# A change to a kernel

A Trainium2 kernel in raw Bass. Each change is traced through the code before it is run; then its result is given, and at the end why.

## The inputs

From the reference program:

~~~python
kernel_name = 'mk_rec_standalone_d1_rec_r8_c40a51'
_drawn_inputs = setup_inputs
def setup_inputs(seed: int=0):
    np.random.seed(seed)
    _w = jnp.asarray
    def _rec_inputs():
        import jax
        import jax.numpy as jnp
        _rk = jax.random.key(seed)
        r_wfts = jax.random.uniform(jax.random.fold_in(_rk, 1), (1024, 5120), jnp.float32, 0.0, 1)
        r_bfts = jax.random.uniform(jax.random.fold_in(_rk, 2), (1024, 5120), jnp.float32, 0.0, 1)
        r_stm = jax.random.uniform(jax.random.fold_in(_rk, 3), (1024, 1), jnp.float32, 0.0, 0.999707)
        return (r_wfts, r_bfts, r_stm)
    r_wfts, r_bfts, r_stm = _rec_inputs()
    def _L0_rec_setup():
        import jax, jax.numpy as jnp
        import numpy as np
        NUM_FEATURES = 5120
        key = jax.random.key(seed)
        ks = jax.random.split(key, 9)
        B = 512
        wfts = jax.random.uniform(ks[0], (B, NUM_FEATURES), dtype=jnp.float32)
        bfts = jax.random.uniform(ks[1], (B, NUM_FEATURES), dtype=jnp.float32)
        stm = jax.random.uniform(ks[2], (B, 1), dtype=jnp.float32)
        s_ft = 1.0 / np.sqrt(NUM_FEATURES)
        ft_w = jax.random.uniform(ks[3], (4, NUM_FEATURES), jnp.float32, -s_ft, s_ft)
        ft_b = jax.random.uniform(ks[4], (4,), jnp.float32, -s_ft, s_ft)
        s1 = 1.0 / np.sqrt(8.0)
        l1_w = jax.random.uniform(ks[5], (8, 8), jnp.float32, -s1, s1)
        l1_b = jax.random.uniform(ks[6], (8,), jnp.float32, -s1, s1)
        l2_w = jax.random.uniform(ks[7], (1, 8), jnp.float32, -s1, s1)
        l2_b = jax.random.uniform(ks[8], (1,), jnp.float32, -s1, s1)
        return {'wfts': wfts, 'bfts': bfts, 'stm': stm, 'ft_w': ft_w, 'ft_b': ft_b, 'l1_w': l1_w, 'l1_b': l1_b, 'l2_w': l2_w, 'l2_b': l2_b}
    _L0_rec_all = _L0_rec_setup()
    _L0_rec_in = {k: v for k, v in _L0_rec_all.items() if k in ('ft_w', 'ft_b', 'l1_w', 'l1_b', 'l2_w', 'l2_b')}
    del _L0_rec_all
    return {'r_wfts': r_wfts, 'r_bfts': r_bfts, 'r_stm': r_stm, 'L0_rec_ft_w': _L0_rec_in['ft_w'], 'L0_rec_ft_b': _L0_rec_in['ft_b'], 'L0_rec_l1_w': _L0_rec_in['l1_w'], 'L0_rec_l1_b': _L0_rec_in['l1_b'], 'L0_rec_l2_w': _L0_rec_in['l2_w'], 'L0_rec_l2_b': _L0_rec_in['l2_b']}
def setup_inputs(seed=0):
    import zlib
    import numpy as np
    out = dict(_drawn_inputs(seed))
    spreads = {}
    factors = {'r_stm': 3.029, 'L0_rec_ft_b': 59.301}
    for name, (base, spread) in spreads.items():
        noise = np.random.default_rng([zlib.crc32(name.encode()), seed]).standard_normal(out[name].shape)
        drawn = base * np.exp(spread * noise) if base else spread * noise
        out[name] = jnp.asarray(drawn.astype(out[name].dtype))
    for name, factor in factors.items():
        out[name] = (out[name] * factor).astype(out[name].dtype)
    return out
~~~

## The kernel

This version passes the check below.

~~~python
from contextlib import ExitStack
import numpy as np
import concourse.bass as bass
from concourse import mybir
from concourse.alu_op_type import AluOpType as ALU
F32 = mybir.dt.float32
P = 128
Q = 32
NQ = P // Q
ROWS, FEATURES = 1024, 5120
TILES = ROWS // P
OUT1 = 4
HID = 2 * OUT1
N = TILES * Q
CHUNKS = 8
UNIT_F = FEATURES // CHUNKS
BLOCKS = UNIT_F // Q
SIDES = 2
HALF_T = TILES // 2
STEP_CHUNKS = 2
STEP_UNITS = STEP_CHUNKS * SIDES
STEPS = CHUNKS // STEP_CHUNKS
UNITS = CHUNKS * SIDES
T_SLOTS = 2
TAIL = [(0, 8, 0, TILES), (8, 4, 0, TILES), (12, 4, 0, TILES), (16, 4, 0, HALF_T), (16, 4, HALF_T, HALF_T)]
GROUPS = NQ
GN = N // GROUPS
PAIRS = GROUPS * NQ
C_SEL, C_MASK, C_OFF, C_REST, C_L2W, C_L2B, C_END = np.cumsum([0, Q, PAIRS, 1, 1, 1, 1]).tolist()
R_SIGN, R_EYE, R_L1W, R_STM, R_FTB, R_L1B, R_END = np.cumsum([0, P, HID, P, N, Q, P]).tolist()
def lay_out_parameters(stm, ft_b, l1_w, l1_b, l2_w, l2_b):
    p = np.arange(P)
    second = p % HID >= OUT1
    cols = np.zeros((P, C_END), np.float32)
    cols[p, C_SEL + p % Q] = 1
    cols[p, C_MASK + p // HID] = 1
    cols[:, C_OFF] = second
    cols[:, C_REST] = ~second
    cols[:, C_L2W] = np.tile(l2_w[0], PAIRS)
    cols[:, C_L2B] = l2_b[0]
    rows = np.zeros((HID, R_END), np.float32)
    rows[p % Q // HID, R_SIGN + p] = np.where(second, -1, 1)
    rows[np.arange(HID), R_EYE + np.arange(HID)] = 1
    rows[:, R_L1W:R_L1W + P] = np.tile(l1_w, (1, PAIRS))
    rows[:NQ, R_STM:R_STM + N] = stm.reshape(TILES, NQ, Q).transpose(1, 0, 2).reshape(NQ, N)
    rows[0, R_FTB:R_FTB + Q] = np.tile(ft_b, Q // OUT1)
    rows[0, R_L1B:R_L1B + P] = np.tile(l1_b, PAIRS)
    return cols, rows
def evaluate(nc, wfts, bfts, ft_w, param_cols, param_rows, out):
    feats = [x.rearrange("(t p) f -> p t f", p=P) for x in (wfts, bfts)]
    with ExitStack() as ctx:
        def sb(name, shape):
            return ctx.enter_context(nc.sbuf_tensor(name, shape, F32))
        def ps(name, shape):
            return ctx.enter_context(nc.psum_tensor(name, shape, F32))
        def sem(name):
            return ctx.enter_context(nc.semaphore(name))
        raw = [sb(f"raw{u}", [P, TILES, UNIT_F]) for u in range(STEP_UNITS)]
        turned = [sb(f"turned{t}", [P, BLOCKS, TILES, Q]) for t in range(T_SLOTS)]
        w_rows = sb("w_rows", [Q, BLOCKS, Q])
        w_cols = sb("w_cols", [Q, BLOCKS, CHUNKS, OUT1])
        w_diag = [sb(f"w_diag{s}", [P, BLOCKS, NQ, 2, OUT1]) for s in range(STEP_CHUNKS)]
        cols = sb("cols", [P, C_END])
        rows = sb("rows", [HID, R_END])
        zero_row = sb("zero_row", [1, Q])
        one_row = sb("one_row", [1, N])
        mix = [sb(f"mix{s}", [P, N]) for s in range(SIDES)]
        l1_diag = sb("l1_diag", [P, PAIRS, HID])
        l2_diag = sb("l2_diag", [P, PAIRS])
        mixed = [sb(f"mixed{s}", [P, N]) for s in range(SIDES)]
        x1 = sb("x1", [P, GN])
        x2 = sb("x2", [P, GN])
        y_out = sb("y_out", [PAIRS, GN])
        acc = [ps(f"acc{s}", [P, 512]) for s in range(SIDES)]
        p_stm = ps("p_stm", [P, 512])
        p_l1w = ps("p_l1w", [P, 512])
        p_x1 = ps("p_x1", [P, 512])
        p_x2 = ps("p_x2", [P, 512])
        p_y = ps("p_y", [P, 512])
        loaded = [sem(f"loaded{h}") for h in range(2 * STEP_UNITS)]
        tail_loaded = [sem(f"tail_loaded{i}") for i in range(len(TAIL))]
        w_in = sem("w_in")
        rows_in = sem("rows_in")
        cols_in = sem("cols_in")
        rows_set = sem("rows_set")
        diag_zeroed = sem("diag_zeroed")
        w_turned = sem("w_turned")
        w_ready = sem("w_ready")
        halves_turned = sem("halves_turned")
        t_free = sem("t_free")
        b_summed = sem("b_summed")
        stm_spread = sem("stm_spread")
        l1_turned = sem("l1_turned")
        mix_ready = sem("mix_ready")
        l1_ready = sem("l1_ready")
        l2_ready = sem("l2_ready")
        w_mixed = sem("w_mixed")
        b_mixed = sem("b_mixed")
        x1_sum = sem("x1_sum")
        x1_ready = sem("x1_ready")
        x2_sum = sem("x2_sum")
        x2_ready = sem("x2_ready")
        y_sum = sem("y_sum")
        y_ready = sem("y_ready")
        stored = sem("stored")
        block = ctx.enter_context(nc.Block())
        @block.sync
        def _(sp):
            def load(step, u, first, blocks, tile, tiles):
                side, chunk = u // STEP_CHUNKS, step * STEP_CHUNKS + u % STEP_CHUNKS
                return sp.dma_start(raw[u][:, tile:tile + tiles, first * Q:(first + blocks) * Q],
                                    feats[side][:, tile:tile + tiles, bass.ds(chunk * UNIT_F + first * Q, blocks * Q)])
            def load_half(step, h):
                load(step, h // 2, 0, BLOCKS, h % 2 * HALF_T, HALF_T).then_inc(loaded[h], 16)
            for h in range(2 * STEP_UNITS):
                load_half(0, h)
                if h == 0:
                    sp.dma_start(w_rows[:].rearrange("p b f -> p (b f)"),
                                 ft_w.rearrange("o (c f) -> c o f", c=CHUNKS)).then_inc(w_in, 16)
                    sp.dma_start(rows[:], param_rows).then_inc(rows_in, 16)
                    sp.dma_start(cols[:], param_cols).then_inc(cols_in, 16)
            with sp.Fori(1, STEPS - 1) as step:
                for h in range(2 * STEP_UNITS):
                    sp.wait_ge(halves_turned, step * (2 * STEP_UNITS) + (h + 1 - 2 * STEP_UNITS))
                    load_half(step, h)
            turned_before = 2 * STEP_UNITS * (STEPS - 2)
            for h in range(2 * (STEP_UNITS - 1)):
                sp.wait_ge(halves_turned, turned_before + h + 1)
                load_half(STEPS - 1, h)
            sp.wait_ge(halves_turned, turned_before + 2 * STEP_UNITS)
            for i, piece in enumerate(TAIL):
                load(STEPS - 1, STEP_UNITS - 1, *piece).then_inc(tail_loaded[i], 16)
            sp.wait_ge(y_ready, 1)
            sp.dma_start(out.rearrange("(a b r) o -> b a (r o)", a=TILES // GROUPS, r=Q),
                         y_out[:].rearrange("b (a r) -> b a r", r=Q)).then_inc(stored, 16)
            sp.wait_ge(stored, 16)
        @block.gpsimd
        def _(pool):
            nc.gpsimd.memset(zero_row[:], 0.0).then_inc(rows_set, 1)
            nc.gpsimd.memset(one_row[:], 1.0).then_inc(rows_set, 1)
            for s in range(STEP_CHUNKS):
                nc.gpsimd.memset(w_diag[s][:], 0.0).then_inc(diag_zeroed, 1)
        @block.scalar
        def _(act):
            def lay_out(chunk, s):
                for q in range(NQ):
                    for twice in range(2):
                        last = nc.scalar.copy(w_diag[s][q * Q:(q + 1) * Q, :, q, twice, :],
                                              w_cols[:, :, bass.ds(chunk, 1), :].rearrange("p b a o -> p b (a o)"))
                    last.then_inc(w_ready, 1)
            act.wait_ge(diag_zeroed, STEP_CHUNKS)
            act.wait_ge(w_turned, 1)
            for s in range(STEP_CHUNKS):
                lay_out(s, s)
            with act.Fori(1, STEPS) as step:
                for s in range(STEP_CHUNKS):
                    act.wait_ge(t_free, step * STEP_UNITS + (T_SLOTS + STEP_CHUNKS + s + 1 - STEP_UNITS))
                    lay_out(step * STEP_CHUNKS + s, s)
        @block.vector
        def _(dve):
            dve.wait_ge(w_in, 16)
            nc.vector.transpose(w_cols[:].rearrange("p b c o -> p (b c o)"),
                                w_rows[:].rearrange("p b f -> p (b f)")).then_inc(w_turned, 1)
            dve.wait_ge(cols_in, 16)
            dve.wait_ge(stm_spread, 1)
            nc.vector.tensor_scalar(mix[0][:], p_stm[:, 0:N], cols[:, C_OFF:C_OFF + 1], None,
                                    ALU.add).then_inc(mix_ready, 1)
            nc.vector.tensor_scalar(mix[1][:], p_stm[:, 0:N], -1.0, cols[:, C_REST:C_REST + 1],
                                    ALU.mult, ALU.add).then_inc(mix_ready, 1)
            mask = cols[:, C_MASK:C_MASK + PAIRS]
            dve.wait_ge(l1_turned, 1)
            nc.vector.tensor_tensor(l1_diag[:], mask.rearrange("p (g a) -> p g a", a=1).broadcast_to([P, PAIRS, HID]),
                                    p_l1w[:, 0:HID].rearrange("p (a h) -> p a h", a=1).broadcast_to([P, PAIRS, HID]),
                                    ALU.mult).then_inc(l1_ready, 1)
            nc.vector.tensor_scalar(l2_diag[:], mask, cols[:, C_L2W:C_L2W + 1], None, ALU.mult).then_inc(l2_ready, 1)
            def turn(u, first, blocks, tile, tiles):
                src = raw[u][:, tile:tile + tiles, first * Q:(first + blocks) * Q]
                dst = turned[u % T_SLOTS][:, first:first + blocks, tile:tile + tiles]
                return nc.vector.transpose(dst.rearrange("p b t r -> p t b r"),
                                           src.rearrange("p t (b f) -> p t b f", f=Q))
            def turn_unit(step, u):
                dve.wait_ge(t_free, step * STEP_UNITS + (u + 1))
                for half in range(2):
                    dve.wait_ge(loaded[2 * u + half], step * 16 + 16)
                    turn(u, 0, BLOCKS, half * HALF_T, HALF_T).then_inc(halves_turned, 1)
            with dve.Fori(0, STEPS - 1) as step:
                for u in range(STEP_UNITS):
                    turn_unit(step, u)
            for u in range(STEP_UNITS - 1):
                turn_unit(STEPS - 1, u)
            dve.wait_ge(t_free, T_SLOTS + UNITS - STEP_CHUNKS)
            dve.wait_ge(mix_ready, 2)
            nc.vector.tensor_tensor(mixed[0][:], acc[0][:, 0:N], mix[0][:], ALU.mult).then_inc(w_mixed, 1)
            dve.wait_ge(t_free, UNITS)
            for i, piece in enumerate(TAIL):
                dve.wait_ge(tail_loaded[i], 16)
                turn(STEP_UNITS - 1, *piece).then_inc(halves_turned, 1)
            dve.wait_ge(b_summed, 1)
            nc.vector.tensor_tensor(mixed[1][:], acc[1][:, 0:N], mix[1][:], ALU.mult).then_inc(b_mixed, 1)
            dve.wait_ge(x1_sum, 1)
            nc.vector.tensor_scalar(x1[:], p_x1[:, 0:GN], 0.0, 1.0, ALU.max, ALU.min).then_inc(x1_ready, 1)
            dve.wait_ge(x2_sum, 1)
            nc.vector.tensor_scalar(x2[:], p_x2[:, 0:GN], 0.0, 1.0, ALU.max, ALU.min).then_inc(x2_ready, 1)
            dve.wait_ge(y_sum, 1)
            nc.vector.tensor_scalar(y_out[:], p_y[0:PAIRS, 0:GN], cols[0:PAIRS, C_L2B:C_L2B + 1], None, ALU.add).then_inc(y_ready, 1)
        @block.tensor
        def _(pe):
            pe.wait_ge(rows_set, 2)
            pe.wait_ge(rows_in, 16)
            for side in range(SIDES):
                for j in range(NQ):
                    bias = nc.tensor.matmul(acc[side][j * Q:(j + 1) * Q, 0:N], rows[0:1, R_FTB:R_FTB + Q] if j == 0 else zero_row[:],
                                            one_row[:], start=True, stop=False)
                    if side == SIDES - 1 and j < T_SLOTS:
                        bias.then_inc(t_free, 1)
            nc.tensor.matmul(p_stm[:, 0:N], rows[0:NQ, R_SIGN:R_SIGN + P], rows[0:NQ, R_STM:R_STM + N],
                             start=True, stop=True).then_inc(stm_spread, 1)
            nc.tensor.matmul(p_l1w[:, 0:HID], rows[:, R_L1W:R_L1W + P], rows[:, R_EYE:R_EYE + HID],
                             start=True, stop=True).then_inc(l1_turned, 1)
            nc.tensor.matmul(p_x2[:, 0:GN], rows[0:1, R_L1B:R_L1B + P], one_row[:, 0:GN], start=True, stop=False)
            def multiply(u, first, blocks, tile, tiles, stop=False):
                side, s = u // STEP_CHUNKS, u % STEP_CHUNKS
                for b in range(first, first + blocks):
                    j = b % NQ
                    last = nc.tensor.matmul(
                        acc[side][j * Q:(j + 1) * Q, tile * Q:(tile + tiles) * Q],
                        w_diag[s][:, b].rearrange("p q a o -> p (q a o)"),
                        turned[u % T_SLOTS][:, b, tile:tile + tiles].rearrange("p t r -> p (t r)"),
                        start=False, stop=stop and b >= BLOCKS - NQ)
                return last
            def multiply_unit(step, u, stop=False):
                if u < STEP_CHUNKS:
                    pe.wait_ge(w_ready, step * (NQ * STEP_CHUNKS) + NQ * (u + 1))
                pe.wait_ge(halves_turned, step * (2 * STEP_UNITS) + 2 * (u + 1))
                multiply(u, 0, BLOCKS, 0, TILES, stop).then_inc(t_free, 1)
            with pe.Fori(0, STEPS - 1) as step:
                for u in range(STEP_UNITS):
                    multiply_unit(step, u)
            for u in range(STEP_UNITS - 1):
                multiply_unit(STEPS - 1, u, stop=u == STEP_CHUNKS - 1)
            def add_groups(side):
                for g in range(GROUPS):
                    last = nc.tensor.matmul(p_x1[g * Q:(g + 1) * Q, 0:GN], cols[:, C_SEL:C_SEL + Q],
                                            mixed[side][:].rearrange("p (a g r) -> p g a r", g=GROUPS, r=Q)[:, g], start=side == 0, stop=side == 1)
                return last
            pe.wait_ge(w_mixed, 1)
            pe.wait_ge(cols_in, 16)
            add_groups(0)
            for i, piece in enumerate(TAIL):
                pe.wait_ge(halves_turned, 2 * (UNITS - 1) + i + 1)
                last = multiply(STEP_UNITS - 1, *piece, stop=i == len(TAIL) - 1)
            last.then_inc(b_summed, 1)
            pe.wait_ge(b_mixed, 1)
            add_groups(1).then_inc(x1_sum, 1)
            pe.wait_ge(l1_ready, 1)
            pe.wait_ge(x1_ready, 1)
            nc.tensor.matmul(p_x2[:, 0:GN], l1_diag[:].rearrange("p g h -> p (g h)"), x1[:],
                             start=False, stop=True).then_inc(x2_sum, 1)
            pe.wait_ge(l2_ready, 1)
            pe.wait_ge(x2_ready, 1)
            nc.tensor.matmul(p_y[0:PAIRS, 0:GN], l2_diag[:], x2[:], start=True, stop=True).then_inc(y_sum, 1)
def kernel(r_wfts, r_bfts, r_stm, L0_rec_ft_w, L0_rec_ft_b, L0_rec_l1_w, L0_rec_l1_b, L0_rec_l2_w, L0_rec_l2_b):
    import concourse.bacc as bacc
    from concourse.bass_utils import run_bass_kernel_spmd
    nc = bacc.Bacc("TRN2", target_bir_lowering=False, num_devices=1)
    small = [np.asarray(x) for x in (r_stm, L0_rec_ft_b, L0_rec_l1_w, L0_rec_l1_b, L0_rec_l2_w, L0_rec_l2_b)]
    cols, rows = lay_out_parameters(*small)
    arrays = {"wfts": np.asarray(r_wfts), "bfts": np.asarray(r_bfts), "ft_w": np.asarray(L0_rec_ft_w),
              "param_cols": cols, "param_rows": rows}
    args = [nc.dram_tensor(name, a.shape, mybir.dt.from_np(a.dtype), kind="ExternalInput").ap()
            for name, a in arrays.items()]
    out = nc.dram_tensor("out", (ROWS, 1), F32, kind="ExternalOutput").ap()
    evaluate(nc, *args, out)
    return run_bass_kernel_spmd(nc, [arrays], core_ids=[0]).results[0]["out"]
~~~

## The check

Each version is built for the chip and then run in the instruction-level simulator with its race detector on. The run must end, and the outputs must be finite and agree with the reference within bounds. A version can fail by a data race, a semaphore race, a deadlock, NaN or inf, wrong values, a read of memory that it has not written, or a refusal by the build. The simulator fills memory that was never written with NaN and refuses most reads of bytes that still belong to an earlier tile.

## Change 1, to the kernel above

~~~diff
--- before.py
+++ after.py
@@ -22,7 +22,10 @@
 STEPS = CHUNKS // STEP_CHUNKS
 UNITS = CHUNKS * SIDES
 T_SLOTS = 2
-TAIL = [(0, 8, 0, TILES), (8, 4, 0, TILES), (12, 4, 0, TILES), (16, 4, 0, HALF_T), (16, 4, HALF_T, HALF_T)]
+TAIL = ([(2, first, blocks, 0, TILES) for first, blocks in ((0, 10), (10, 5), (15, 5))]
+        + [(3, first, 4, 0, TILES) for first in (0, 4, 8, 12)]
+        + [(3, 16, 4, tile, tiles) for tile, tiles in ((0, 4), (4, 2), (6, 2))])
+LATE = TAIL[-1][3] * Q
 GROUPS = NQ
 GN = N // GROUPS
 PAIRS = GROUPS * NQ
@@ -124,12 +127,12 @@
                     sp.wait_ge(halves_turned, step * (2 * STEP_UNITS) + (h + 1 - 2 * STEP_UNITS))
                     load_half(step, h)
             turned_before = 2 * STEP_UNITS * (STEPS - 2)
-            for h in range(2 * (STEP_UNITS - 1)):
+            for h in range(2 * STEP_CHUNKS):
                 sp.wait_ge(halves_turned, turned_before + h + 1)
                 load_half(STEPS - 1, h)
-            sp.wait_ge(halves_turned, turned_before + 2 * STEP_UNITS)
             for i, piece in enumerate(TAIL):
-                load(STEPS - 1, STEP_UNITS - 1, *piece).then_inc(tail_loaded[i], 16)
+                sp.wait_ge(halves_turned, turned_before + 2 * (piece[0] + 1))
+                load(STEPS - 1, *piece).then_inc(tail_loaded[i], 16)
             sp.wait_ge(y_ready, 1)
             sp.dma_start(out.rearrange("(a b r) o -> b a (r o)", a=TILES // GROUPS, r=Q),
                          y_out[:].rearrange("b (a r) -> b a r", r=Q)).then_inc(stored, 16)
@@ -186,17 +189,20 @@
             with dve.Fori(0, STEPS - 1) as step:
                 for u in range(STEP_UNITS):
                     turn_unit(step, u)
-            for u in range(STEP_UNITS - 1):
+            for u in range(STEP_CHUNKS):
                 turn_unit(STEPS - 1, u)
-            dve.wait_ge(t_free, T_SLOTS + UNITS - STEP_CHUNKS)
-            dve.wait_ge(mix_ready, 2)
-            nc.vector.tensor_tensor(mixed[0][:], acc[0][:, 0:N], mix[0][:], ALU.mult).then_inc(w_mixed, 1)
-            dve.wait_ge(t_free, UNITS)
-            for i, piece in enumerate(TAIL):
+            for i, (u, *part) in enumerate(TAIL):
+                dve.wait_ge(t_free, STEP_UNITS * (STEPS - 1) + u + 1)
+                if i == 1:
+                    dve.wait_ge(t_free, T_SLOTS + UNITS - STEP_CHUNKS)
+                    dve.wait_ge(mix_ready, 2)
+                    nc.vector.tensor_tensor(mixed[0][:], acc[0][:, 0:N], mix[0][:], ALU.mult).then_inc(w_mixed, 1)
                 dve.wait_ge(tail_loaded[i], 16)
-                turn(STEP_UNITS - 1, *piece).then_inc(halves_turned, 1)
-            dve.wait_ge(b_summed, 1)
-            nc.vector.tensor_tensor(mixed[1][:], acc[1][:, 0:N], mix[1][:], ALU.mult).then_inc(b_mixed, 1)
+                turn(u, *part).then_inc(halves_turned, 1)
+            for lot, (start, end) in enumerate(((0, LATE), (LATE, N))):
+                dve.wait_ge(b_summed, lot + 1)
+                nc.vector.tensor_tensor(mixed[1][:, start:end], acc[1][:, start:end], mix[1][:, start:end],
+                                        ALU.mult).then_inc(b_mixed, 1)
             dve.wait_ge(x1_sum, 1)
             nc.vector.tensor_scalar(x1[:], p_x1[:, 0:GN], 0.0, 1.0, ALU.max, ALU.min).then_inc(x1_ready, 1)
             dve.wait_ge(x2_sum, 1)
@@ -236,21 +242,23 @@
             with pe.Fori(0, STEPS - 1) as step:
                 for u in range(STEP_UNITS):
                     multiply_unit(step, u)
-            for u in range(STEP_UNITS - 1):
+            for u in range(STEP_CHUNKS):
                 multiply_unit(STEPS - 1, u, stop=u == STEP_CHUNKS - 1)
             def add_groups(side):
                 for g in range(GROUPS):
                     last = nc.tensor.matmul(p_x1[g * Q:(g + 1) * Q, 0:GN], cols[:, C_SEL:C_SEL + Q],
                                             mixed[side][:].rearrange("p (a g r) -> p g a r", g=GROUPS, r=Q)[:, g], start=side == 0, stop=side == 1)
                 return last
-            pe.wait_ge(w_mixed, 1)
-            pe.wait_ge(cols_in, 16)
-            add_groups(0)
             for i, piece in enumerate(TAIL):
-                pe.wait_ge(halves_turned, 2 * (UNITS - 1) + i + 1)
-                last = multiply(STEP_UNITS - 1, *piece, stop=i == len(TAIL) - 1)
-            last.then_inc(b_summed, 1)
-            pe.wait_ge(b_mixed, 1)
+                if i == 3:
+                    pe.wait_ge(w_mixed, 1)
+                    pe.wait_ge(cols_in, 16)
+                    add_groups(0)
+                pe.wait_ge(halves_turned, 2 * (UNITS - STEP_CHUNKS) + i + 1)
+                last = multiply(*piece, stop=i == len(TAIL) - 1)
+                if i >= len(TAIL) - 2:
+                    last.then_inc(b_summed, 1)
+            pe.wait_ge(b_mixed, 2)
             add_groups(1).then_inc(x1_sum, 1)
             pe.wait_ge(l1_ready, 1)
             pe.wait_ge(x1_ready, 1)
~~~

### Trace

1. Hunks in order.
 - `TAIL` grows to ten pieces that carry the unit: three for unit 2, four for unit 3, three more for unit 3's last four blocks. `LATE = TAIL[-1][3] * Q` = 6 * 32 = 192.
 - SP: only four halves of the last step use `loaded`. The rest go through `tail_loaded[0..9]` after a wait on `halves_turned`.
 - DVE: two `turn_unit` calls in the last step. The tail covers units 2 and 3, with the `mixed[0]` product at i == 1. `mixed[1]` is made in two lots, columns 0:192 and 192:256, behind `b_summed` 1 and 2.
 - PE: two `multiply_unit` calls in the last step. The tail runs ten pieces, with `add_groups(0)` at i == 3, `b_summed` raised at i = 8 and i = 9, and a wait for `b_mixed` 2.

2. Constants: STEPS 4, STEP_UNITS 4, UNITS 16, BLOCKS 20, TILES 8, Q 32, N 256. Unit 2 covers blocks 0-9, 10-14 and 15-19 over all tiles. Unit 3 covers blocks 0-15 over all tiles, then 16-19 over tiles 0-3, 4-5 and 6-7. Every block and tile is met once. `load(STEPS - 1, *piece)`, `turn(u, *part)` and `multiply(*piece, ...)` each receive (u, first, blocks, tile, tiles) in their own order.

3. Could a tail load overwrite `raw` before it is turned? `turned_before` = 8 * 2 = 16. Piece u = 2 waits for 22 and u = 3 for 24. Step 2 raises `halves_turned` from 16 to 24, with unit 2's second half at 22 and unit 3's at 24. The wait `turned_before + 2 * (piece[0] + 1)` closes it. For the four ordinary halves, h = 0 waits for 17 and h = 3 for 20, as required.

4. Could `turned` be overwritten early? `t_free` starts with two bias increments. Loop units 0..11 bring it to 14, and last-step units 12 and 13 to 16. Unit 14 waits for 4 * 3 + 2 + 1 = 15, so unit 12 is done with slot 0. Unit 15 waits for 16, so unit 13 is done with slot 1. A middle trip, step 1 u = 2, waits for 7 and means units 0..4 are done; slot 0's last user was unit 4. No wait needs more than 16, the new final value.

5. Removed waits: `dve.wait_ge(t_free, UNITS)` was 16 and reappears as the u = 3 value. ACT in step 3 waits for 13 and 14, covering units 10 and 11, the last step-2 readers of `w_diag[0]` and `w_diag[1]`. Nothing rewrites `w_diag` afterwards, so the tail multiplies read chunks 6 and 7 correctly. PE met `w_ready` in units 12 and 13.

6. PE counts: the last ordinary turn leaves `halves_turned` at 28. The tail waits for 28 + i + 1, that is 29 at i = 0, 33 at i = 4 and 38 at i = 9; DVE raises one per piece. Matches exactly.

7. Can DVE and PE block each other? DVE at i == 1 needs `t_free` 16, from unit 13, which needs only `halves_turned` 28. PE at i == 3 needs `w_mixed`, issued by DVE at i == 1, before the turns for i = 1..3. DVE waits on `b_summed` only after all ten turns. No cycle exists.

8. `mixed[0]` reads `acc[0]` after `t_free` 16, when units 12 and 13, the last w-side writers, are complete. PE meanwhile writes `acc[1]`, another 2 KiB bank. Ordered, and in separate banks.

9. Are columns 0:192 of `acc[1]` final at `b_summed` 1? Its increment is on i = 8's last matmul, and the Trainium skill on TensorE says matmuls complete in program order. Tiles 0-5 then have all blocks, so the values are final. `stop` is missing there, but `last_mm` has no observable effect on hardware. Numerically, the lots are right.

10. What runs beside the first lot? After i = 8, PE needs only `pe.wait_ge(halves_turned, 38)` for i = 9. That increment comes from DVE's tenth turn, which DVE issues before its `b_summed` wait. DVE's first lot needs only `b_summed` 1. So i = 9's four matmuls and `acc[1][:, 0:192]`'s read have the same predecessors, and neither waits for the other.

11. Which memory do they touch? `acc[1]` is `ps("acc1", [P, 512])` in F32: 2048 bytes per partition, one whole bank. Piece i = 9 has b = 16..19, so j = 0..3: PE writes all four quadrants at columns 192:256. DVE reads columns 0:192 on all 128 partitions. The bytes are disjoint, but bank and quadrants are shared. Does disjointness excuse it? The Trainium skill on PSUM says a TensorE write and a VectorE access in one bank × quadrant at once collide even at disjoint columns, with wrong data for the reader, and that guarding must be by bank × quadrant rather than by address.

12. Might another line order them? `b_mixed` is awaited by PE only after i = 9. `b_summed` 2 is awaited by DVE only after the first lot. `tail_loaded[9]` precedes the tenth turn, hence both. Nothing separates them. In the old code the single `dve.wait_ge(b_summed, 1)` followed the last multiply, so this overlap is new. The second lot waits for 2 and has no PE write beside it.

13. The rest: `mixed[1]` lots are disjoint and PE waits for `b_mixed` 2. Semaphores number 8 + 10 + 24 = 42. SBUF and PSUM shapes are unchanged. Transposes remain in 32 × 32 blocks, and the smallest matmul has 64 columns. The product slices have equal shapes, with one PSUM input.

14. Weighing: loads, slots, counts and sums hold. The one fault is the early lot, DVE reading bank `acc[1]` while PE may write it in piece 9. The overlap is likely by design, since both become ready around the end of piece 8. The residual doubt is whether the detector counts disjoint columns of a bank; the check names bank conflicts as races. The forecast is a data race on PSUM.

Verdict before the run: it fails with a data race (chance of passing: 20 in 100).

### Result

The version failed with a data race.

~~~text
PsumBankConflict: PSUM bank conflict (core 0): PE WRITE(acc1) and the earlier DVE READ(acc1) both use PSUM bank 1, partitions 0-31, and nothing orders them: the earlier instruction is DVE instruction #45 and engine PE is only synchronized with DVE instructions through #44.
Prior Instruction I-322 : DVE TensorTensor wait:S[b_summed]>=1 out=[dt.float32@mixed1_set:[[256, 128], [1, 192]]] in=[dt.float32@acc1_set:[[512, 128], [1, 192]], dt.float32@mix1_set:[[256, 128], [1, 192]]] op=AluOpType.mult  update:S[b_mixed]++1
Current Instruction I-553 :  PE Matmult wait:S[halves_turned]>=38 out=[dt.float32@acc1_set+192:[[512, 32], [1, 64]]] in=[dt.float32@turned1_set+4288:[[5120, 128], [1, 64]], dt.float32@w_diag1_set+512:[[640, 128], [1, 32]]] start_tensor_calc=False stop_tensor_calc=True tile_size=(128, 32) tile_position=(0, 0) 
~~~

## Trying a fix

Steps 10 to 12 found it: I-322 is the first lot, DVE #45, and I-553 the first matmul of piece 9, synchronized only through #44, the tenth turn. Issuing that lot before the tenth turn puts the read behind the existing `halves_turned` 38 wait and keeps both lots.

~~~diff
--- before.py
+++ after.py
@@ -192,4 +192,8 @@
             for u in range(STEP_CHUNKS):
                 turn_unit(STEPS - 1, u)
+            def mix_lot(lot, start, end):
+                dve.wait_ge(b_summed, lot)
+                nc.vector.tensor_tensor(mixed[1][:, start:end], acc[1][:, start:end], mix[1][:, start:end],
+                                        ALU.mult).then_inc(b_mixed, 1)
             for i, (u, *part) in enumerate(TAIL):
                 dve.wait_ge(t_free, STEP_UNITS * (STEPS - 1) + u + 1)
@@ -198,10 +202,9 @@
                     dve.wait_ge(mix_ready, 2)
                     nc.vector.tensor_tensor(mixed[0][:], acc[0][:, 0:N], mix[0][:], ALU.mult).then_inc(w_mixed, 1)
+                if i == len(TAIL) - 1:
+                    mix_lot(1, 0, LATE)
                 dve.wait_ge(tail_loaded[i], 16)
                 turn(u, *part).then_inc(halves_turned, 1)
-            for lot, (start, end) in enumerate(((0, LATE), (LATE, N))):
-                dve.wait_ge(b_summed, lot + 1)
-                nc.vector.tensor_tensor(mixed[1][:, start:end], acc[1][:, start:end], mix[1][:, start:end],
-                                        ALU.mult).then_inc(b_mixed, 1)
+            mix_lot(2, LATE, N)
             dve.wait_ge(x1_sum, 1)
             nc.vector.tensor_scalar(x1[:], p_x1[:, 0:GN], 0.0, 1.0, ALU.max, ALU.min).then_inc(x1_ready, 1)
~~~

The first lot starts after piece 8 and precedes the turn that raises `halves_turned` to 38, so all four matmuls of piece 9 follow it. Piece 8 needs only 37, so the earlier DVE wait closes no cycle, and `b_mixed` still ends at 2. The ordering rests on a later DVE instruction's increment covering an earlier one, as ACT's `w_ready` already does for its first copies. A fault hidden in the final stages remains possible but unlikely. Chance of passing: 93 in 100.

The patched version stopped with an error in the simulator.

~~~text
RuntimeError: Attempt to read from psum tensor acc1 but that data is in the middle of an accumulation group. 
~~~

### A second try, on top of the first

The bank conflict is no longer the reported fault; another one that it hid now shows. After piece 8 the first lot reads `acc[1]` columns 0:192, while `stop=i == len(TAIL) - 1` closes the group only in piece 9, at i = 9. The read therefore meets an open accumulation group in all four quadrants, wherever before piece 9 it stands. In the starting kernel only columns 128:256 received `stop`, yet the read of 0:256 after it passed, so the simulator does not demand a stop on every column. The change's early lot set this off. A repair has to read after the closing matmuls. An added stop in piece 8 would leave piece 9 accumulating into a closed group, which no printed line shows accepted. Hence one whole product after piece 9, with one count each of `b_summed` and `b_mixed`; the ten-piece tail and the early `mixed[0]` stay.

~~~diff
--- before.py
+++ after.py
@@ -26,5 +26,4 @@
         + [(3, first, 4, 0, TILES) for first in (0, 4, 8, 12)]
         + [(3, 16, 4, tile, tiles) for tile, tiles in ((0, 4), (4, 2), (6, 2))])
-LATE = TAIL[-1][3] * Q
 GROUPS = NQ
 GN = N // GROUPS
@@ -192,8 +191,4 @@
             for u in range(STEP_CHUNKS):
                 turn_unit(STEPS - 1, u)
-            def mix_lot(lot, start, end):
-                dve.wait_ge(b_summed, lot)
-                nc.vector.tensor_tensor(mixed[1][:, start:end], acc[1][:, start:end], mix[1][:, start:end],
-                                        ALU.mult).then_inc(b_mixed, 1)
             for i, (u, *part) in enumerate(TAIL):
                 dve.wait_ge(t_free, STEP_UNITS * (STEPS - 1) + u + 1)
@@ -202,9 +197,8 @@
                     dve.wait_ge(mix_ready, 2)
                     nc.vector.tensor_tensor(mixed[0][:], acc[0][:, 0:N], mix[0][:], ALU.mult).then_inc(w_mixed, 1)
-                if i == len(TAIL) - 1:
-                    mix_lot(1, 0, LATE)
                 dve.wait_ge(tail_loaded[i], 16)
                 turn(u, *part).then_inc(halves_turned, 1)
-            mix_lot(2, LATE, N)
+            dve.wait_ge(b_summed, 1)
+            nc.vector.tensor_tensor(mixed[1][:], acc[1][:, 0:N], mix[1][:], ALU.mult).then_inc(b_mixed, 1)
             dve.wait_ge(x1_sum, 1)
             nc.vector.tensor_scalar(x1[:], p_x1[:, 0:GN], 0.0, 1.0, ALU.max, ALU.min).then_inc(x1_ready, 1)
@@ -260,7 +254,7 @@
                 pe.wait_ge(halves_turned, 2 * (UNITS - STEP_CHUNKS) + i + 1)
                 last = multiply(*piece, stop=i == len(TAIL) - 1)
-                if i >= len(TAIL) - 2:
+                if i == len(TAIL) - 1:
                     last.then_inc(b_summed, 1)
-            pe.wait_ge(b_mixed, 2)
+            pe.wait_ge(b_mixed, 1)
             add_groups(1).then_inc(x1_sum, 1)
             pe.wait_ge(l1_ready, 1)
~~~

The only read of `acc[1]` now follows piece 9's last matmul, after `stop` in all four quadrants, so neither the bank conflict nor the open group remains. This is the starting kernel's form of read, over 0:256. `b_summed` and `b_mixed` each rise once and are awaited at 1; the ten turns and `halves_turned` 38 are untouched. A fault in the later stages, never reached so far, is the small risk left. Chance of passing: 95 in 100.

The patched version passed the check.

The run confirms that the whole product after piece 9 meets neither a bank conflict nor an open group; it is not run on a chip. It cures the fault by returning to the starting kernel's single read of `acc[1]`, and gives up the early lot, and with it any overlap with the last piece. The ten pieces and the early `mixed[0]` remain. "A repair has to read after the closing matmuls" says too much: the seven PSUM tensors leave one of the eight banks free, and a group of its own there for the late columns was not tried. Whether the first try's order alone closes the conflict is unproven, since that run stopped at the open group.

## Why change 1 failed

The first fault is decided by the rule in the Trainium skill on PSUM: guard by bank and 32-partition quadrant, not by address. Before the change, the one `b_summed` count after the last multiply kept every PE write to `acc[1]` ahead of the product.

The second fault is a rule of the simulator: it refuses a read of PSUM data whose accumulation group is open. The bias matmuls open the group with `start=True`, and `stop` comes in the last piece. The early lot breaks this rule even where it is ordered against piece 9. The same skill allows a synchronised read of a partial sum on hardware, so this second refusal shows no harm on a chip.

The first fault would harm a chip when the two accesses overlap: the skill records `PSUM_COLLISION`, status 1004 and wrong data for the reader even at disjoint columns. How often they would overlap on a chip is not run.

One product after the last matmul of piece 9 meets both rules, since matmuls complete in program order.

The trace in hindsight. The forecast was right. Steps 10 to 12 decided it, and the message settles step 14's doubt whether disjoint columns count. Step 9 holds for hardware, where `last_mm` has no observable effect, but it passed over the simulator's own rule: the first try's run refused the early read because the group was open. Step 7 is false in "which needs only `halves_turned` 28": unit 13 also waits for `w_ready` 32, whose last ACT copies wait for `t_free` 14, reached with unit 11, so there is still no cycle. Step 13 is false in "the smallest matmul has 64 columns": the one into `p_l1w[:, 0:HID]` has 8, and 64 is the smallest among the tail's pieces. Step 14 is false in "the check names bank conflicts as races": the check lists data races and semaphore races but does not mention PSUM banks; the message shows that the detector counts them. The other counts hold on recount: waits of 22 and 24, `t_free` 15 and 16, `halves_turned` 29 to 38, and 42 semaphores. The patched version keeps the ten pieces, their loads and their slot waits, and its pass agrees, for the simulator, with the conclusions of steps 3 to 8.

To carry over. When a product out of PSUM is split so that part of it starts before the last matmuls, check whether those matmuls write the same bank and quadrant with no wait between them and the read, and, for this simulator, whether the accumulation group has had its `stop`; final values and disjoint columns neither order the read nor close the group.
